# A change to a kernel

A Trainium2 kernel in raw Bass. Each change is traced through the code before it is run; then its result is given, and at the end why.

## The inputs

The reference program's inputs, by name, type and shape:

~~~text
x: float32 [8, 256, 256]
ctx_1024: float32 [8, 256, 256]
mask_BxS2_ff1: float32 [8, 256]
g_xattn: float32 [2]
g_ffn: float32 [2]
L0_ffn_Wg: float32 [256, 16]
L0_ffn_bg: float32 [16]
L0_ffn_W1: float32 [16, 256, 1024]
L0_ffn_b1: float32 [16, 1024]
L0_ffn_W2: float32 [16, 1024, 256]
L0_ffn_b2: float32 [16, 256]
L1_xattn_wq: float32 [256, 256]
L1_xattn_wk: float32 [256, 256]
L1_xattn_wv: float32 [256, 256]
L1_xattn_ln_gamma: float32 [256]
L1_xattn_ln_beta: float32 [256]
L1_xattn_dense_w: float32 [256, 256]
L1_xattn_dense_b: float32 [256]
L1_ffn_rn_g: float32 [256]
L1_ffn_rn_b: float32 [256]
L1_ffn_router_w: float32 [8, 256]
L1_ffn_router_b: float32 [8]
L1_ffn_ln_g: float32 [8, 256]
L1_ffn_ln_b: float32 [8, 256]
L1_ffn_w1: float32 [8, 256, 1024]
L1_ffn_b1: float32 [8, 1024]
L1_ffn_w2: float32 [8, 1024, 256]
L1_ffn_b2: float32 [8, 256]
~~~

## The kernel

This version passes the check below. Parts that the changes do not touch are left out, as marked.

~~~python
from contextlib import ExitStack
import numpy as np
import concourse.bass as bass
from concourse import mybir
F32, BF16, I32 = mybir.dt.float32, mybir.dt.bfloat16, mybir.dt.int32
ACT = mybir.ActivationFunctionType
ALU = mybir.AluOpType
AX = mybir.AxisListType
P = 128
B, S, D = 8, 256, 256
NT = B * S // P
H, DH = 16, 16
HU = 8
NU = 2 * B
TERMS = 6
KR = TERMS * DH
KM = KR + 3
BF16_ONES = float(np.array([0x3F803F80], np.uint32).view(np.float32)[0])
NEG = -1.0e30
class Unit:
    def __init__(self, c, reg=None):
        self.c, self.reg = c, reg
    def __add__(self, d):
        return Unit(self.c + d, self.reg)
    def __sub__(self, d):
        return Unit(self.c - d, self.reg)
    def times(self, a, b=0):
        return a * self.c + b if self.reg is None else self.reg * (4 * a) + (a * self.c + b)
    def over4(self, a, b=0):
        return a * (self.c // 4) + b if self.reg is None else self.reg * a + (a * (self.c // 4) + b)
    def tile(self):
        return 2 * (self.c // 2) if self.reg is None else self.reg * 4 + 2 * (self.c // 2)
    def turn(self, m, a):
        k = a * (self.c // m + 1)
        return k if self.reg is None else self.reg * (a * (4 // m)) + k
    def mod(self, m):
        return self.c % m
    def valid(self):
        return self.reg is not None or 0 <= self.c < NU
    def prepared(self):
        return self.reg is not None or 0 <= self.c <= NU
    def splits(self):
        if self.reg is None and self.c in SPLIT_AT:
            return [Unit(u) for u in SPLIT_AT[self.c]]
        return [self + 2] if (self + 2).prepared() else []
TICKS = {}
def wait(e, sem, value):
    if not isinstance(value, int):
        e.wait_ge(sem, value)
        if e.engine in TICKS:
            e.sem_inc(TICKS[e.engine], 1)
    elif value > 0:
        e.wait_ge(sem, value)
# ... lines 54 to 59 left out
NORM_GROUPS = ((0, 4), (4, 8), (8, 12), (12, 14), (14, 16))
ROOT_AT = {13: 0, 14: 1}
EARLY = 3 * GT
def over_units(e, step, first=-2, last=NU + 2):
    for n in range(first, LOOP_FROM):
        step(Unit(n))
    with e.Fori(0, LOOPS, 1) as i:
        for j in range(4):
            step(Unit(LOOP_FROM + j, i))
    for n in range(LOOP_FROM + 4 * LOOPS, last + 1):
        step(Unit(n))
def attention(nc, top, a, K):
    x_sb, ctx_sb, gates, identf = K["x"], K["ctx"], K["gates"], K["identf"]
    rows_ln, route = K["ln_b"], K["route"]
    x, ctx_in, g_x, g_f = a["x"], a["ctx_1024"], a["g_xattn"], a["g_ffn"]
    with ExitStack() as ctx:
        sb = lambda n, s, d: ctx.enter_context(nc.sbuf_tensor("a_" + n, s, d))
        ps = lambda n, s, d: ctx.enter_context(nc.psum_tensor(n, s, d))
# ... lines 78 to 85 stand in the diff
        parts = sb("parts", [P, 2, 6, S], BF16)
        res = sb("res", [P, 2 * S], F32)
        q6 = sb("q6", [P, 4, HU, S], BF16)
        k6 = sb("k6", [P, 4, HU, S], BF16)
        nm = sb("nm", [P, 2, HU, 2], F32)
        mres = sb("mres", [P, 2, HU], F32)
        mp = sb("mp", [P, 2, 2, 3, HU], BF16)
        mts = sb("mts", [3 * HU, 2, 2, P], BF16)
# ... lines 94 to 100 stand in the diff
        O = ps("O", [P, 512], F32)
        M = ps("M", [P, 512], F32)
        MT = M[0:3 * HU, 0:P].bitcast(BF16).rearrange("p (c t) -> p c t", c=2)
        s_x = [sem(f"s_x{i}") for i in range(len(GROUPS))]
        s_cx = [sem(f"s_cx{i}") for i in range(len(GROUPS))]
        s_g, s_tg = sem("s_g"), sem("s_tg")
        s_cst, s_ones = sem("s_cst"), sem("s_ones")
        s_st, s_rs, s_dv, s_mr = sem("s_st"), sem("s_rs"), sem("s_dv"), sem("s_mr")
        s_qn, s_cu, s_v, s_tt = sem("s_qn"), sem("s_cu"), sem("s_v"), sem("s_tt")
        s_p1, s_r1, s_p2, s_p3 = sem("s_p1"), sem("s_r1"), sem("s_p2"), sem("s_p3")
        s_scw = [sem(f"s_scw{i}") for i in range(2)]
        s_q6 = [sem(f"s_q6{i}") for i in range(4)]
# ... lines 113 to 119 stand in the diff
        xT_turned = [v[:].rearrange("p c t -> p (c t)").rearrange("p (a b t) -> p a b t", a=2, b=2) for v in S1]
        logits = M[:, 0:NT * E0].rearrange("p (t e) -> p t e", e=E0)
        route.place_banks(xT_turned, logits)
        def sync(e):
            def load(dst, src, i, s):
                t0, t1 = GROUPS[i]
                e.dma_start(dst[:, t0:t1, :], src.rearrange("b (c p) d -> p (b c) d", p=P)[:, t0:t1, :]).then_inc(s[i], 16)
            load(x_sb, x, 0, s_x)
# ... lines 128 to 132 left out
            load(x_sb, x, 1, s_x)
            load(ctx_sb, ctx_in, 2, s_cx)
            load(x_sb, x, 2, s_x)
            load(ctx_sb, ctx_in, 3, s_cx)
            def write_parts(u):
                wait(e, s_p3, u.times(2, 2))
                if u.reg is not None or u.c >= 4:
                    v = u - 4
                    wait(e, s_q6[v.mod(4)], v.over4(96, 96))
                for f in range(3):
                    e.dma_start(scr[u.mod(4), f].rearrange("d h s t -> h d (s t)"),
                                parts[:, u.mod(2), 2 * f:2 * f + 2, :].rearrange("p s t -> p (s t)")).then_inc(s_scw[u.mod(2)], 16)
            def read_heads(u):
                wait(e, s_s2, (u - 4).times(4, 4))
                cnt = 48 * (u.c // 2 + 1) if u.reg is None else u.reg * 96 + 48 * (u.c // 2 + 1)
                wait(e, s_scw[u.mod(2)], cnt)
                for r0, f0, nf in ((0, 0, 3), (3 * DH, 1, 2), (5 * DH, 2, 1)):
                    for s, dst in ((0, q6), (1, k6)):
                        ff = (0, 3 - f0) if s == 0 else (f0, 3)
                        e.dma_start(dst[r0:r0 + DH * nf, u.mod(4), :, :],
                                    scr[u.mod(4), ff[0]:ff[1], :, :, s, :].rearrange("f d h t -> (f d) h t")
                                    ).then_inc(s_q6[u.mod(4)], 16)
            def step(n):
                if n.reg is None and n.c == 13:
                    route.load(e, a)
                m = n - 1
                if m.valid():
                    wait(e, s_mte, m.times(1, 1))
                    e.dma_start(q6[KR:KM, m.mod(4), :, :],
                                mts[:, m.mod(2), :, :].rearrange("p c t -> p (c t)")).then_inc(s_m[m.mod(4)], 16)
                if n.reg is None and n.c == -2:
                    write_parts(Unit(0))
                    write_parts(Unit(1))
                    read_heads(Unit(0))
                elif n.reg is None and n.c == -1:
                    write_parts(Unit(2))
                    read_heads(Unit(1))
                    write_parts(Unit(3))
                    read_heads(Unit(2))
                    load(x_sb, x, 3, s_x)
                    load(x_sb, x, 4, s_x)
                elif n.reg is None and n.c == 0:
                    read_heads(Unit(3))
                    load(ctx_sb, ctx_in, 4, s_cx)
                elif n.reg is None and n.c == 1:
                    lin.load(e)
                    write_parts(Unit(4))
                elif n.reg is None and n.c == 2:
                    read_heads(Unit(4))
                else:
                    for u in n.splits():
                        write_parts(u)
                        read_heads(u)
            over_units(e, step, -2, NU)
            e.wait_ge(s_q6[NU % 4], 96 * (NU // 4 + 1))
            e.wait_ge(s_zr, 1)
            clear_rows(e, K["y0"], K)
        def pool(e):
            c = [0]
            def cst(ins):
                c[0] += 1
                ins.then_inc(s_cst, 1)
                e.wait_ge(s_cst, c[0])
            e.memset(mhalf[:], -0.5).then_inc(s_cst, 1)
            e.memset(x_sb[:, NT:, :], 0.0).then_inc(s_cst, 1)
            e.memset(ctx_sb[:, NT:, :], 0.0).then_inc(s_cst, 1)
            e.memset(rstd[:, NT:], 0.0).then_inc(s_cst, 1)
# ... lines 200 to 216 stand in the diff
            c[0] += 8
            def copy_ctx(n):
                wait(e, s_tt, (n - 2).times(1, 1))
                e.tensor_copy(cu[:, n.mod(2), :, :], ctx_sb[:, bass.ds(n.tile(), 2), P * n.mod(2):P * n.mod(2) + P]
                              ).then_inc(s_cu, 1)
# ... lines 222 to 225 left out
            def shift(g):
# ... lines 227 to 230 left out
                e.tensor_scalar(nmr[:, sl], nmr[:, sl], -1.0, None, ALU.mult).then_inc(s_nm, 1)
            def split(u):
                pr = parts[:, u.mod(2)]
                wait(e, s_r1, u.times(1, 1))
                e.tensor_copy(pr[:, 2:4, :].rearrange("p s t -> p (s t)"), res[:]).then_inc(s_p2, 1)
# ... lines 236 to 241 stand in the diff
            copy_ctx(Unit(0))
            def step(n):
                first = n.reg is None and n.c < 0
                if n.reg is None and n.c == -2:
                    copy_ctx(Unit(1))
# ... lines 247 to 261 left out
                if m.valid():
                    r = m.mod(2)
                    src = nm[:, r].rearrange("p h c -> p c h")
                    wait(e, s_mx, m.times(HU, HU))
                    wait(e, s_mt, (m - 2).times(1, 1))
                    e.tensor_copy(mp[:, r, :, 0, :], src).then_inc(s_mp, 1)
                    wait(e, s_mp, m.times(4, 1))
                    e.tensor_tensor(mres[:], src, mp[:, r, :, 0, :], ALU.subtract).then_inc(s_mp, 1)
                    wait(e, s_mp, m.times(4, 2))
# ... lines 271 to 276 stand in the diff
                if (n + 2).prepared() and not first and not (n.reg is None and n.c == 0):
                    copy_ctx(n + 3)
                if n.valid():
                    r = n.mod(4)
                    wait(e, s_pv, (n - 4).times(2, 3))
                    e.tensor_copy(v32[:, r, :, :, 0:DH],
                                  ctx_sb[:, bass.ds(n.tile(), 2), P * n.mod(2):P * n.mod(2) + P].rearrange(
                                      "p c (h d) -> p c h d", d=DH)).then_inc(s_v, 1)
# ... lines 285 to 287 left out
                if n.reg is None and n.c == 1:
                    split(Unit(4))
                if n.reg is None and n.c == 2:
                    e.wait_ge(s_cx[3], 16)
# ... lines 292 to 297 stand in the diff
            e.memset(K["tri"][:], 1.0).then_inc(s_zr, 1)
            e.memset(K["onesf"][:], 1.0).then_inc(s_zr, 1)
            e.wait_ge(s_zr, 4)
# ... lines 301 to 308 stand in the diff
                for c in range(2):
                    t = n.tile() + c
                    e.activation(qn[:, n.mod(2), c:c + 1, :], x_sb[:, bass.ds(t, 1), P * n.mod(2):P * n.mod(2) + P],
                                 ACT.Identity, bias=nmr[:, bass.ds(t, 1)], scale=rstd[:, bass.ds(t, 1)]).then_inc(s_qn, 1)
# ... lines 313 to 317 left out
            def exps(m, u):
                wait(e, s_s2, m.times(4, u + 1))
                wait(e, s_pv, (m - 1).times(2, u // 2 + 1))
                e.activation(pexp[:, u].rearrange("p a b t -> p (a b t)"),
                             S2[u % 2][:].rearrange("p a b t -> p (a b t)"), ACT.Exp).then_inc(s_e, 1)
            def first_parts(u):
                wait(e, s_tt, u.times(1, 1))
                if u.reg is not None or u.c >= 2:
                    v = u - 2
                    cnt = 48 * (v.c // 2 + 1) if v.reg is None else v.reg * 96 + 48 * (v.c // 2 + 1)
                    wait(e, s_scw[u.mod(2)], cnt)
                e.activation(parts[:, u.mod(2), 0:6:5, :], M[:].rearrange("p (s t) -> p s t", s=2),
                             ACT.Copy).then_inc(s_p1, 1)
            def maxima(w):
                wait(e, s_mt, w.times(1, 1))
                if w.reg is not None or w.c >= 2:
                    v = w - 2
                    wait(e, s_m[v.mod(4)], v.over4(16, 16))
                e.activation(mts[:, w.mod(2)], MT, ACT.Copy).then_inc(s_mte, 1)
            def beside(c):
# ... lines 338 to 341 left out
                if c == 1:
                    e.wait_ge(s_nm, 3)
# ... lines 344 to 349 left out
            def opening(c):
                copy = lambda o, i: e.activation(o, i, ACT.Copy)
                if c == -2:
# ... lines 353 to 356 left out
                    e.wait_ge(s_nm, 2)
# ... lines 358 to 367 left out
            def step(n):
                m, u = n - 2, n + 2
                first = n.reg is None and n.c < 0
                if first:
                    opening(n.c)
                if m.valid():
                    exps(m, 0)
                if n.reg is None and n.c == NU + 2:
                    route.keep_turned_scalar(e, 4)
                if (m - 1).valid():
                    evac(m - 1, 1)
                if n.reg is None and n.c in (0, 1):
                    beside(n.c)
                elif not first:
                    for v in n.splits():
                        first_parts(v)
                if (n - 1).valid() and not (n.reg is None and n.c == 1):
                    maxima(n - 1)
                if m.valid():
                    exps(m, 1)
                if m.valid():
                    exps(m, 2)
                    evac(m, 0)
                    exps(m, 3)
                if n.reg is None and n.c == 2:
                    e.wait_ge(s_nm, 5)
                if u.prepared() and not first and not (n.reg is None and n.c in (0, 1)):
                    normalise(n + 3)
            e.wait_ge(s_nm, 1)
            e.wait_ge(s_cst, 5)
# ... lines 398 to 401 left out
            over_units(e, step)
            route.keep_turned_scalar(e, 5)
        def vector(e):
            def shift(g):
                sl = slice(*GROUPS[g])
                e.wait_ge(s_rs, g + 1)
                e.scalar_tensor_tensor(nmr[:, sl], mv[:, sl, 0], -1.0, rstd[:, sl], ALU.mult, ALU.mult).then_inc(s_nm, 1)
            def statistics(g):
# ... lines 410 to 412 left out
                for t in range(t0, t1):
                    e.bn_stats(stats[:, t, :], x_sb[:, t, :]).then_inc(s_dv, 1)
# ... lines 415 to 418 left out
                e.tensor_scalar(vare[:, sl], mv[:, sl, 1], 1e-5, None, ALU.add).then_inc(s_st, 1)
            def residual(u):
                wait(e, s_p1, u.times(1, 1))
                wait(e, s_p3, (u - 1).times(2, 2))
                e.tensor_tensor(res[:].rearrange("p (s t) -> p s t", s=2), M[:].rearrange("p (s t) -> p s t", s=2),
                                parts[:, u.mod(2), 0:6:5, :], ALU.subtract).then_inc(s_r1, 1)
            def ones(r):
                e.memset(k6[KR:KM, r].rearrange("p h t -> p (h t)").bitcast(F32), BF16_ONES).then_inc(s_ones, 1)
            statistics(0)
            shift(0)
            def norm(m, g):
# ... lines 430 to 452 stand in the diff
                    norm(m - 1, 0)
                if n.valid():
                    heads(n, 0, 2)
                if n.reg is None:
                    rows_ahead(n.c)
                if n.valid():
                    heads(n, 2, 3)
                if n.reg is None and n.c == -2:
                    residual(Unit(0))
                    statistics(1)
                    residual(Unit(1))
                    ones(0)
                    ones(1)
                elif n.reg is None and n.c == -1:
                    residual(Unit(2))
                    ones(2)
                    residual(Unit(3))
                    ones(3)
                    statistics(2)
                elif not (n.reg is None and n.c == 1):
                    for v in n.splits():
                        residual(v)
                if n.valid():
                    heads(n, 3, 4)
                if (m - 1).valid():
                    norm(m - 1, 1)
                if n.reg is None and n.c in (1, 2):
                    statistics(n.c + 2)
                if n.valid():
                    heads(n, 4, 8)
                if n.reg is None and n.c == 1:
                    residual(Unit(4))
                if n.reg is None and n.c == 2:
                    e.wait_ge(s_tg, 2)
                if n.reg is None and n.c == NU:
                    route.keep_turned_vector(e, 0)
# ... lines 489 to 503 stand in the diff
                    rows_ln.take(e, GT + 2, 2 * GT)
                    rows_ln.variances(e, 1)
                if c == NU - 2:
                    rows_ln.shift(e, 0)
                    route.normalise(e, 0, GT)
                if c == NU - 1:
# ... lines 510 to 516 stand in the diff
                    route.keep_turned_vector(e, 1)
                    rows_ln.shift(e, 2)
                    route.normalise(e, 2 * GT, EARLY)
# ... lines 520 to 533 stand in the diff
                wait(e, s_mte, (u - 4).times(1, 1))
                wait(e, s_r1, u.times(1, 0))
                for s, src in ((0, qn), (1, cu)):
                    for c in range(2):
                        i = e.transpose(M[:, S * s + P * c:S * s + P * c + P], src[:, u.mod(2), c, :], identf[:])
                i.then_inc(s_tt, 1)
            def max_transposes(m):
                wait(e, s_mp, m.times(4, 4))
                wait(e, s_r1, (m + 3).times(1, 1) if (m + 3).prepared() else NU + 1)
                for c in range(2):
                    i = e.transpose(MT[:, c, :], mp[:, m.mod(2), c].rearrange("p f h -> p (f h)"), ident[:])
                i.then_inc(s_mt, 1)
            def pass1(n, h):
                r = n.mod(4)
                if h == 0:
                    wait(e, s_q6[r], n.over4(96, 96))
# ... lines 550 to 559 stand in the diff
                if u == 0:
                    wait(e, s_m[r], m.over4(16, 16))
                    if m.reg is None and m.c == 0:
                        e.wait_ge(s_ones, 4)
                wait(e, s_e, m.times(4, u - 1))
                for a in range(2):
                    h = 2 * u + a
                    for c in range(2):
# ... lines 568 to 574 stand in the diff
                wait(e, s_e, m.times(4, 2 * g + 2))
                wait(e, s_v, m.times(1, 1))
                wait(e, s_n, m.times(2, g))
                for c in range(2):
                    for j in range(4):
                        i = e.matmul(O[32 * j:32 * j + 32, 0:S], v32[:, m.mod(4), c, 4 * g + j, :],
                                     pexp[:, 2 * g + j // 2, j % 2, c, :], start=(c == 0), stop=(c == 1),
                                     skip_group_check=True)
# ... lines 583 to 588 left out
            def step(n):
                m = n - 2
                if n.reg is None and n.c == 2:
                    lin.tensor_free(e, IN_START)
                project = PROJECT_AT.get(n.c) if n.reg is None else None
                for u in range(4):
                    if u == 2 and (n - 1).valid():
                        max_transposes(n - 1)
                    if n.valid():
                        pass1(n, 2 * u)
                        pass1(n, 2 * u + 1)
                    if m.valid():
                        pass2(m, u)
                    if n.reg is None and n.c == NU + 2 and u == 0:
                        route.multiply(e, 2)
                    if u == 0 and (m - 1).valid():
                        values(m - 1, 1)
                    if u == (3 if n.reg is None and n.c == 1 else 0):
                        for i, v in enumerate(n.splits()):
                            split_transposes(v)
                            if project is not None and n.c < 0 and project[i][1] > project[i][0]:
                                lin.project(e, *project[i], turned, product, s_cx)
                    if project is not None and n.c >= 0 and u // 2 < project[1] - project[0]:
                        t = project[0] + u // 2
                        if u % 2 == 0:
                            lin.turn(e, t, turned, s_cx)
                        else:
                            lin.multiply(e, t, product)
                    if u == 1 and (m - 1).valid():
                        out_transposes(m - 1, 1)
                    if u == 2 and m.valid():
                        values(m, 0)
                    if n.reg is None and n.c >= NU:
                        router(n.c - NU, u)
                    if u == 3 and m.valid():
                        out_transposes(m, 0)
            def router(step, u):
                if step == 0 and u == 1:
                    e.wait_ge(s_mx, HU * NU)
                    route.turn(e, 0)
                if step == 0 and u == 3:
                    route.turn(e, 1)
                if step == 1:
                    route.turn(e, 2 + u)
                if step == 1 and u == 2:
                    e.wait_ge(s_mte, NU)
                    route.multiply(e, 0)
                if step == 1 and u == 3:
                    route.multiply(e, 1)
            over_units(e, step)
            e.wait_ge(s_q6[NU % 4], 96 * (NU // 4 + 1))
        return Head(sync, tensor, scalar, vector, pool, None)
class Chain:
    def __init__(self, e, sem, count=0):
        self.e, self.sem, self.count = e, sem, count
# ... lines 644 to 660 left out
class RowNorm:
    def __init__(self, sem, name, x_sb, tmp, eps=1e-5):
        self.stats, self.mv, self.vare, self.mhalf, self.rstd, self.nmr = tmp
        self.x, self.eps = x_sb, eps
        self.s_st, self.s_mv, self.s_var, self.s_rs, self.s_nm = (
            sem(name + n) for n in ("_stats", "_mv", "_var", "_rstd", "_nmr"))
    def cols(self, g):
        return slice(*NORM_GROUPS[g])
# ... lines 669 to 671 left out
    def variances(self, e, g):
        e.wait_ge(self.s_st, NORM_GROUPS[g][1])
        for t in range(*NORM_GROUPS[g]):
            e.bn_aggr(self.mv[:, t, :], self.stats[:, t, :]).then_inc(self.s_mv, 1)
        e.wait_ge(self.s_mv, NORM_GROUPS[g][1])
        e.tensor_scalar(self.vare[:, self.cols(g)], self.mv[:, self.cols(g), 1], self.eps, None, ALU.add).then_inc(self.s_var, 1)
    def root(self, e, g):
        e.wait_ge(self.s_var, g + 1)
        e.tensor_tensor(self.rstd[:, self.cols(g)], self.vare[:, self.cols(g)], self.mhalf[:, self.cols(g)],
                        ALU.pow).then_inc(self.s_rs, 1)
    def shift(self, e, g):
        e.wait_ge(self.s_rs, g + 1)
        e.scalar_tensor_tensor(self.nmr[:, self.cols(g)], self.mv[:, self.cols(g), 0], -1.0, self.rstd[:, self.cols(g)],
                               ALU.mult, ALU.mult).then_inc(self.s_nm, 1)
COPIED_BY_SCALAR = (4, 5, 7)
class Router:
# ... lines 688 to 704 left out
    def normalise(self, e, first, end):
        e.wait_ge(self.norm.s_nm, 1 + max(g for g, (t0, _) in enumerate(NORM_GROUPS) if t0 <= first))
        for t in range(first, end):
            e.tensor_scalar(self.xn[:, t, :], self.K["x"][:, t, :], self.norm.rstd[:, t:t + 1], self.norm.nmr[:, t:t + 1],
                            ALU.mult, ALU.add).then_inc(self.s_ln, 1)
    def normalise_scalar(self, e, first, end):
        e.wait_ge(self.norm.s_nm, 1 + max(g for g, (t0, _) in enumerate(NORM_GROUPS) if t0 <= first))
# ... lines 712 to 746 left out
def first_max(c, e, lg, ne, mx, w, wm, oh, iw):
    sh = [P, NT, ne]
    c(e.tensor_reduce(mx, lg, axis=AX.X, op=ALU.max))
    c(e.tensor_tensor(w, lg, mx.unsqueeze(2).to_broadcast(sh), ALU.is_equal))
    c(e.tensor_tensor(w, w, iw, ALU.mult))
    c(e.tensor_reduce(wm, w, axis=AX.X, op=ALU.max))
# ... lines 753 to 756 left out
def prefix_counts(e, counts, oh, ne, tri, ones):
    i = e.matmul(counts.rearrange("p t e -> p (t e)"), tri[:], oh[:].rearrange("p t e -> p (t e)"),
                 start=True, stop=True)
    for t in range(NT - 1):
        n = NT - 1 - t
        i = e.matmul(counts[:, t + 1:NT, :], ones[:], oh[:, t:t + 1, :].to_broadcast([P, n, ne]),
                     start=False, stop=True, skip_group_check=True)
# ... lines 764 to 772 left out
def expert_tiles(nc, sem, pre, K, tiles, rows_dram, y_dram, table, func, cols, load, load_small, side, head, banks):
# ... lines 774 to 777 left out
    with ExitStack() as ctx:
        sb = lambda n, s, d: ctx.enter_context(nc.sbuf_tensor(pre + n, s, d))
# ... lines 780 to 795 left out
        with nc.Block() as block:
# ... lines 797 to 887 left out
            def _(e):
# ... lines 889 to 893 left out
                def out(n):
# ... lines 895 to 898 left out
                    e.tensor_tensor(yo[:, n % YR], Y[n % 2][:, 0:D], b2b[:, n % 4], ALU.add).then_inc(s_y, 1)
# ... lines 900 to 911 left out
            def _(e):
                def fetch(n):
                    r = n % GR
                    wait(e, s_t, n - GR + 1)
                    e.indirect_dma_start(rows[:, r], None, rows_dram, bass.IndirectOffsetOnAxis(ap=table[:, n, 0:1], axis=0),
                                         bounds_check=TOK - 1, oob_is_err=False).then_inc(s_rw[r], 16)
                def store(n):
                    wait(e, s_y, n + 1)
                    e.indirect_dma_start(y_dram, bass.IndirectOffsetOnAxis(ap=table[:, n, 1:2], axis=0), yo[:, n % YR],
# ... lines 921 to 933 left out
def top2_tiles(nc, sem, K, table, cols, load, load_small, out, s_gt, head, banks):
# ... lines 935 to 938 left out
    with ExitStack() as ctx:
        sb = lambda n, s: ctx.enter_context(nc.sbuf_tensor("e1_" + n, s, F32))
# ... lines 941 to 955 left out
        with nc.Block() as block:
# ... lines 957 to 1035 left out
            def _(e):
                def evac(n):
# ... lines 1038 to 1041 left out
                    for k in range(2):
                        i = e.tensor_scalar(rT[:, r, k, :], T[r][:, P * k:P * k + P], col[:, n % 4, NJ + k:NJ + k + 1],
                                            col[:, n % 4, NJ + 2 + k:NJ + 3 + k], ALU.mult, ALU.add)
                    i.then_inc(s_te, 1)
                def result(n):
# ... lines 1047 to 1051 left out
                    e.tensor_tensor(yo[:, r], Y[n % 2][:, 0:D], b2b[:, n % 4], ALU.add).then_inc(s_b, 1)
# ... lines 1053 to 1065 left out
            def _(e):
                outs = out.rearrange("b s d -> (b s) d")
                by = lambda n, i: bass.IndirectOffsetOnAxis(ap=table[:, n, i:i + 1], axis=0)
# ... lines 1069 to 1077 left out
                def add_rows(n):
# ... lines 1079 to 1081 left out
                    e.indirect_dma_start(outs, by(n, 2), yo[:, n % YR], None, bounds_check=TOK - 1, oob_is_err=False,
                                         compute_op=ALU.add).then_inc(s_os[n % YR], 16)
# ... lines 1084 to 1100 left out
def number_rows(e, place, part, ttile, k, s):
    for dst, pattern, base, mul in ((place, [[1, P]], 0, 0), (part, [[0, NT]], 0, 1), (ttile, [[1, NT]], k * NT, 0)):
        e.iota(dst[:], pattern=pattern, base=base, channel_multiplier=mul, allow_small_or_imprecise_dtypes=True).then_inc(s, 1)
# ... lines 1104 to 1141 left out
def list_table(c, e, table, lists, n, f, ii, s_tab):
    used, part, tile = (lists[:, n * i:n * i + n] for i in range(3))
    c(e.tensor_copy(f[:, 0, :], part))
    c(e.scalar_tensor_tensor(f[:, 0, :], tile, float(P), f[:, 0, :], ALU.mult, ALU.add))
    c(e.tensor_copy(ii, f[:, 0, :]))
    e.tensor_scalar(table[:, :, 0], ii, TOK - 1, None, ALU.bitwise_and).then_inc(s_tab, 1)
    c(e.scalar_tensor_tensor(f[:, 1, :], used, -float(SKIP), f[:, 0, :], ALU.mult, ALU.add))
    e.tensor_scalar(table[:, :, 1], f[:, 1, :], float(SKIP), None, ALU.add).then_inc(s_tab, 1)
def switch_layer(nc, sem, a, K, before):
    gates, route = K["gates"], K["route"]
    with ExitStack() as ctx:
        sb = lambda n, s, d: ctx.enter_context(nc.sbuf_tensor("b_" + n, s, d))
# ... lines 1154 to 1159 left out
        with ExitStack() as c2:
# ... lines 1161 to 1205 left out
            def route_pool(e):
                before.pool(e)
                e.iota(route.iw[:], pattern=[[-1, E0]], base=E0, channel_multiplier=0,
# ... lines 1209 to 1265 left out
            def route_vector(e):
# ... lines 1267 to 1271 left out
                c(e.tensor_tensor(lg[:], route.logits, route.bg[:].unsqueeze(1).to_broadcast([P, NT, E0]), ALU.add))
# ... lines 1273 to 1280 left out
                c(e.tensor_reduce(pos, w[:], axis=AX.X, op=ALU.add))
# ... lines 1282 to 1286 left out
                c(e.tensor_reduce(se, ex[:], axis=AX.X, op=ALU.add))
# ... lines 1288 to 1291 left out
            def load(e, n, second, dst, s, free):
                free()
                load_w0(e, a, n, second, dst, s)
            def load_small(e, n, col, s_col, b2, s_b2):
                e.dma_start(col, b1T[:, bass.ds(n.times(NJ), NJ)]).then_inc(s_col, 16)
                e.dma_start(b2, a["L0_ffn_b2"][bass.ds(n.times(1), 1), :].to_broadcast([P, D])).then_inc(s_b2, 16)
            expert_tiles(nc, sem, "e0_", K, E0, K["rows"], K["y0"], table, ACT.Relu, NJ, load, load_small, lin,
                         Head(route_sync, route_tensor, route_scalar, route_vector, route_pool, stored, late=late), banks)
def load_w0(e, a, n, second, dst, s):
    if second:
        src = a["L0_ffn_W2"].rearrange("e (j p) d -> p (e j) d", p=P)[:, bass.ds(n.times(NJ), NJ), :]
    else:
        src = a["L0_ffn_W1"].rearrange("e (k p) f -> p (e k) f", p=P)[:, bass.ds(n.times(2), 2), :]
    e.dma_start(dst, src).then_inc(s, 16)
# ... lines 1306 to 1308 left out
class KeysValues:
# ... lines 1310 to 1357 left out
        sb = lambda n, s: ctx.enter_context(nc.sbuf_tensor("kv_" + n, s, F32))
        self.headm, self.mask = sb("headm", [P, HU]), sb("mask", [P, HW])
        self.bd = sb("bd", [P, B, 2, HW])
    def head_mask(self, e):
        c, headm, mask = Chain(e, self.s_hm), self.headm, self.mask
        c(e.memset(headm[:], 1.0))
        c(e.affine_select(out=headm[:], in_=headm[:], compare_op=ALU.is_ge, fill=0.0, base=0,
                          pattern=[[-DH, HU]], channel_multiplier=1))
        c(e.affine_select(out=headm[:], in_=headm[:], compare_op=ALU.is_ge, fill=0.0, base=DH - 1,
                          pattern=[[DH, HU]], channel_multiplier=-1))
        c(e.tensor_copy(mask[:, 0:P].rearrange("p (h d) -> p h d", d=DH),
                        headm[:].unsqueeze(2).to_broadcast([P, HU, DH])))
# ... lines 1370 to 1392 left out
        sb = lambda n, s: ctx.enter_context(nc.sbuf_tensor("kv_" + n, s, F32))
# ... lines 1394 to 1463 left out
    def centre(self, e, means):
# ... lines 1465 to 1468 left out
        for i, (w, parts) in enumerate(((self.wq, P), (self.wd, P), (self.db, 1))):
            m = self.mean[0:parts, 2 * i:2 * i + (2 if parts > 1 else 1)]
            c(e.tensor_reduce(m, w[:], axis=AX.X, op=ALU.add))
            c(e.tensor_scalar(m, m, -1.0 / D, None, ALU.mult))
            if parts > 1:
                for k in range(2):
                    c(e.tensor_scalar(w[:, k, :], w[:, k, :], m[:, k:k + 1], None, ALU.add))
            else:
                c(e.tensor_scalar(w[:], w[:], m, None, ALU.add))
# ... lines 1478 to 1485 left out
    def complete(self, e, t):
# ... lines 1487 to 1493 left out
        for i in range(2):
            e.wait_ge(self.s_kf, 5 * t + 2 + i)
            e.scalar_tensor_tensor(self.tk[:, r, D * i:D * i + D], self.tk[:, r, D * i:D * i + D], self.rs[:, r, i:i + 1],
                                   self.bet[:], ALU.mult, ALU.add).then_inc(self.s_kf, 1)
        e.wait_ge(self.s_kf, 5 * t + 4)
        e.tensor_scalar(self.key[:, t, :], self.tk[:, r, 0:D], 0.0, EPS_K, ALU.max, ALU.add).then_inc(self.s_kz, 1)
# ... lines 1500 to 1536 left out
def linear_attention(nc, sem, a, K, out, states):
    x_sb, gates, lin = K["x"], K["gates"], K["lin"]
    wq, wd, db, gam, bet = lin.wq, lin.wd, lin.db, lin.gam, lin.bet
    with ExitStack() as ctx:
        sb = lambda n, s, d=F32: states.enter_context(nc.sbuf_tensor("c_" + n, s, d))
# ... lines 1542 to 1563 left out
        flat = nc.dram_tensor("c_flat", [B, H, S, DH], F32, kind="Internal").ap()
# ... lines 1565 to 1572 left out
        s_ds, s_rz, s_zi, s_zz, s_zt, s_ze, s_lg, s_lge = (
            sem("c_" + n) for n in ("ds", "rz", "zi", "zz", "zt", "ze", "lg", "lge"))
# ... lines 1575 to 1577 left out
        (s_cst, s_gb, s_db, s_kv, s_bd, s_ad, s_tx, s_xe, s_u, s_bn, s_rc, s_ap, s_qt, s_qe, s_rl, s_at, s_z, s_an, s_ot, s_oe,
# ... lines 1579 to 1585 left out
        def sync(e):
# ... lines 1587 to 1598 left out
            for b in range(B):
                for t in (2 * b, 2 * b + 1):
                    e.wait_ge(s_an, t + 1)
                    e.dma_start(flat[b, :, P * (t % 2):P * (t % 2) + P, :].rearrange("h n d -> n h d"),
                                att[:, t % 4, :].rearrange("p (h d) -> p h d", d=DH)).then_inc(s_fl[b % 2], 16)
                e.wait_ge(s_fl[b % 2], 32 * (b // 2 + 1))
                for t in (2 * b, 2 * b + 1):
                    wait(e, s_ot, t - 3)
                    e.dma_start(mixed[:, t % 4, :],
                                flat[b].rearrange("h (r i) d -> (h r) (i d)", i=DH)[P * (t % 2):P * (t % 2) + P, :]
                                ).then_inc(s_mi[t % 4], 16)
            store_rows(e, out.rearrange("b s d -> (b s) d"), x_sb, K["s_kept"], ready=lambda g: e.wait_ge(s_x2, GT * g + GT))
            store_rows(e, K["rows"], z, K["s_kept"], ready=lambda g: e.wait_ge(s_zz, GT * g + GT))
        def pool(e):
            c = Chain(e, s_cst)
# ... lines 1614 to 1625 left out
            def rectified(t):
# ... lines 1627 to 1629 left out
                e.tensor_scalar(qr[:, r], qT[:, r], 0.0, EPS_K, ALU.max, ALU.add).then_inc(s_rl, 1)
            def scaled(t):
# ... lines 1632 to 1635 left out
                e.tensor_tensor(dn[:, r], dn[:, r], bet[:], ALU.add).then_inc(s_gm, 1)
                e.wait_ge(s_gm, 2 * t + 2)
                e.tensor_tensor(x_sb[:, t, :], x_sb[:, t, :], dn[:, r], ALU.add).then_inc(s_x2, 1)
            def columns():
                e.wait_ge(s_cl, 2)
                for dst, r0, n in ((0, R_B1, NJ), (NJ, R_G, 2), (NJ + 2, R_B, 2)):
                    e.tensor_copy(top["par"][:, :, dst:dst + n], colT[:, r0:r0 + n * E1].rearrange("p (e n) -> p e n", n=n))
                for k in range(2):
                    for dst, r0 in ((wr, R_RG), (wb, R_RB)):
                        i = e.tensor_scalar(dst[:, k, :], colT[:, R_W + k:R_RG:2], colT[:, r0 + k:r0 + k + 1], None, ALU.mult)
# ... lines 1646 to 1653 left out
        def tensor(e):
            def key_values(b):
                lin.state(e, b, banks[b % 2], s_kv)
            def turn_x(t):
                e.wait_ge(s_ad, t + 1)
                wait(e, s_xe, t)
                for k in range(2):
                    i = e.transpose(TX[:, P * k:P * k + P], x_sb[:, t, P * k:P * k + P], K["identf"][:])
# ... lines 1662 to 1701 left out
            def router_bias():
                e.wait_ge(s_wr, 1)
                e.wait_ge(s_cst, 4)
# ... lines 1705 to 1746 left out
        def scalar(e):
            e.wait_ge(s_cst, 4)
# ... lines 1749 to 1763 left out
            def root(t):
                e.wait_ge(s_vq, t + 1)
                e.activation(rs[:, t % 2], rs[:, t % 2], ACT.Sqrt, bias=eps[:, 0:1]).then_inc(s_sq, 1)
# ... lines 1767 to 1784 left out
            for i in range(END):
# ... lines 1786 to 1789 left out
                if 0 <= i - 2 < NT:
                    root(i - 2)
# ... lines 1792 to 1806 left out
        def vector(e):
# ... lines 1808 to 1810 left out
            def add_expert(t):
# ... lines 1812 to 1814 left out
                e.scalar_tensor_tensor(x_sb[:, t, :], y0[:, t, :], K["gk0"][:, t:t + 1], x_sb[:, t, :], ALU.mult, ALU.add
                                       ).then_inc(s_ad, 1)
            def measure_x(t):
                e.wait_ge(s_ad, t + 1)
                e.bn_stats(st[:, t % 4, 0, :], x_sb[:, t, :]).then_inc(s_bn, 1)
            def measure(t):
# ... lines 1821 to 1830 left out
                e.scalar_tensor_tensor(rs[:, r], mvx[:, r, 1:2], EPS_LN, mvu[:, r, 1:2], ALU.mult, ALU.add).then_inc(s_vq, 1)
# ... lines 1832 to 1837 left out
            def divide(t):
# ... lines 1839 to 1842 left out
                e.tensor_scalar(zr[:, r], AT[:, :, P:HW], EPS_K, None, ALU.add).then_inc(s_z, 1)
# ... lines 1844 to 1846 left out
                e.tensor_tensor(att[:, t % 4, :].rearrange("p (h g d) -> p h g d", h=2, d=DH),
                                AT[:, :, 0:P].rearrange("p h (g d) -> p h g d", d=DH),
                                zr[:, r].unsqueeze(3).to_broadcast([P, 2, HU, DH]), ALU.mult).then_inc(s_an, 1)
# ... lines 1850 to 1856 left out
            def measure_z(t):
                e.wait_ge(s_x2, t + 1)
                e.bn_stats(std[:, t, :], x_sb[:, t, :]).then_inc(s_ds, 1)
                e.wait_ge(s_ds, 2 * t + 1)
                e.bn_aggr(mvd[:, t, :], std[:, t, :]).then_inc(s_ds, 1)
            def normalise(t):
# ... lines 1863 to 1865 left out
                e.tensor_scalar(z[:, t, :], x_sb[:, t, :], mvd[:, t, 0:1], rd[:, t], ALU.subtract, ALU.mult).then_inc(s_zz, 1)
            for i in range(END):
# ... lines 1868 to 1886 left out
                if i == 8:
                    e.wait_ge(s_raw, 16 * 7)
                    e.wait_ge(s_rbm, 1)
                    e.tensor_tensor(rbw[:], DNB[0][:, 0:E1], rb[:], ALU.add).then_inc(s_rb, 1)
# ... lines 1891 to 1896 left out
            e.tensor_tensor(top["lg"][:], LG, rbw[:].unsqueeze(1).to_broadcast([P, NT, E1]), ALU.add).then_inc(s_lge, 1)
            e.wait_ge(s_lge, 1)
        return Head(sync, tensor, scalar, vector, pool, None)
def top2_layer(nc, sem, a, K, out, before):
    x_sb, gates = K["x"], K["gates"]
    par, lg = K["top"]["par"], K["top"]["lg"]
    with ExitStack() as ctx:
        sb = lambda n, s, d=F32: ctx.enter_context(nc.sbuf_tensor("d_" + n, s, d))
# ... lines 1905 to 1910 left out
        def entry(e, n, k, top):
            return e.value_load(etab[0:1, k, bass.ds(n.times(1), 1)], min_val=0, max_val=top)
        def load(e, n, second, dst, s, free):
            x, new = entry(e, n, 0, E1 - 1), entry(e, n, 1, 1)
            if second:
                src = a["L1_ffn_w2"].rearrange("e (j p) d -> p (e j) d", p=P)[:, bass.ds(x * NJ, NJ), :]
            else:
                src = a["L1_ffn_w1"].rearrange("e (k p) f -> p (e k) f", p=P)[:, bass.ds(x * 2, 2), :]
            free()
            e.dma_start(dst, src, **({} if n.reg is None and n.c < 2 else {"cond": new})).then_inc(s, 16)
        def load_small(e, n, col, s_col, b2, s_b2):
            x = entry(e, n, 0, E1 - 1)
            e.dma_start(col, par[:, bass.ds(x, 1), :]).then_inc(s_col, 16)
            e.dma_start(b2, a["L1_ffn_b2"][bass.ds(x, 1), :].to_broadcast([P, D])).then_inc(s_b2, 16)
# ... lines 1925 to 1930 left out
        with ExitStack() as c2:
# ... lines 1932 to 1970 left out
            def route_pool(e):
                before.pool(e)
                e.iota(iw[:], pattern=[[0, NT], [-1, E1]], base=E1, channel_multiplier=0,
                       allow_small_or_imprecise_dtypes=True).then_inc(s_io, 1)
                for dst, pattern, base, mul in ((sf, [[P, HALF], [P * HALF, 2], [0, E1 - 1]], 0, 0), (slots, [[1, HALF], [HALF, 2]], 0, 0),
                                                (part, [[0, NT]], 0, 1), (ttile[0], [[1, NT]], 0, 0), (ttile[1], [[1, NT]], NT, 0),
                                                (place, [[1, P], [0, PG]], 0, 0)):
                    e.iota(dst[:], pattern=pattern, base=base, channel_multiplier=mul,
# ... lines 1979 to 2012 left out
            def route_vector(e):
# ... lines 2014 to 2017 left out
                tf, endt, base, one8 = (t8[:, i, :] for i in range(4))
                sh = [P, NT, E1]
                first_max(c, e, lg[:], E1, m1, w[:], wm, oh[0], iw[:])
                c(e.scalar_tensor_tensor(lg[:], oh[0], -3.0e38, lg[:], ALU.mult, ALU.add))
                first_max(c, e, lg[:], E1, m2, w[:], wm, oh[1], iw[:])
                c(e.tensor_tensor(both[:], oh[0], oh[1], ALU.add))
                c(e.memset(one8, 1.0))
                c(e.memset(es[:, 1, 0:2], 1.0))
                with nc.allow_low_precision("counts of at most 16"):
                    c(e.tensor_reduce(asum[:], both[:].rearrange("p t e -> p e t"), axis=AX.X, op=ALU.add))
# ... lines 2028 to 2033 left out
                c(e.tensor_scalar(i8[:, 0, :], G[:, 256:256 + E1], float(P - 1), None, ALU.add))
                c(e.tensor_scalar(i8[:, 1, :], i8[:, 0, :], -P, None, ALU.bitwise_and))
                c(e.tensor_copy(tf, i8[:, 1, :]))
                c(e.tensor_tensor_scan(endt, one8, tf, 0.0, ALU.mult, ALU.add))
                c(e.tensor_tensor(base, endt, tf, ALU.subtract))
                c(e.tensor_tensor(cb[:], Cv, base.unsqueeze(1).to_broadcast(sh), ALU.add))
                c(e.tensor_tensor(sg[:], sf[:, 0:SLOTS, :], endt[:, 0:E1 - 1].unsqueeze(1).to_broadcast([P, SLOTS, E1 - 1]),
                                  ALU.is_ge))
                c(e.tensor_reduce(es[:, 0, :], sg[:], axis=AX.X, op=ALU.add))
# ... lines 2043 to 2046 left out
                c(e.tensor_reduce(s1[:], w2[:], axis=AX.X, op=ALU.add))
# ... lines 2048 to 2050 left out
                c(e.scalar_tensor_tensor(spos[:], stl[:], -float(P), s1[:], ALU.mult, ALU.add))
# ... lines 2052 to 2063 left out
                c(e.tensor_scalar(pp, ed, 1.0, None, ALU.add))
# ... lines 2065 to 2091 left out
def program(nc, a, out):
    with ExitStack() as ctx:
        sb = lambda n, s, d: ctx.enter_context(nc.sbuf_tensor(n, s, d))
        sem = lambda n: ctx.enter_context(nc.semaphore(n))
        K = {"x": sb("x_sb", [P, NT + 2, D], F32), "ctx": sb("ctx_sb", [P, NT + 2, D], F32),
# ... lines 2097 to 2149 left out
~~~

## The check

Each version is built for the chip and then run in the instruction-level simulator with its race detector on. The run must end, and the outputs must be finite and agree with the reference within bounds. A version can fail by a data race, a semaphore race, a deadlock, NaN or inf, wrong values, a read of memory that it has not written, or a refusal by the build. The simulator fills memory that was never written with NaN and refuses most reads of bytes that still belong to an earlier tile.

## Change 1, to the kernel above

~~~diff
--- before.py
+++ after.py
@@ -78,8 +78,9 @@
         sem = top
         stats, mv, vare, mhalf, rstd, nmr = K["ln"]
         ident = sb("ident", [P, P], BF16)
-        low = sb("low", [P, P], BF16)
-        upp = sb("upp", [P, P], BF16)
+        band = sb("band", [P, 3, P], BF16)
+        upp, low = band[:, 0], band[:, 2]
+        bands = [band[:, 1:3].rearrange("p a t -> p (a t)"), band[:, 0:2].rearrange("p a t -> p (a t)")]
         qn = sb("qn", [P, 2, 2, P], F32)
         cu = sb("cu", [P, 2, 2, P], F32)
         v32 = sb("v32", [P, 4, 2, HU, 32], F32)
@@ -94,7 +95,7 @@
         pexp = sb("pexp", [P, 4, 2, 2, S], F32)
         ot = sb("ot", [P, S], F32)
         rz = sb("rz", [P, 2, 4], F32)
-        on = sb("on", [P, 2, 4 * DH], F32)
+        on = sb("on", [P, 2, 2, 4 * DH], F32)
         scr = nc.dram_tensor("scr", [4, 3, DH, HU, 2, S], BF16, kind="Internal").ap()
         S1 = [ps(f"S1{i}", [P, 2, S], F32) for i in range(2)]
         S2 = [ps(f"S2{i}", [P, 2, 2, S], F32) for i in range(2)]
@@ -113,7 +114,7 @@
         s_m = [sem(f"s_m{i}") for i in range(4)]
         s_s1, s_mx, s_mp, s_mt, s_mte = sem("s_s1"), sem("s_mx"), sem("s_mp"), sem("s_mt"), sem("s_mte")
         s_s2, s_e, s_pv, s_oe, s_ot, s_n = (sem(n) for n in ("s_s2", "s_e", "s_pv", "s_oe", "s_ot", "s_n"))
-        s_xw, s_zr, s_nm = sem("s_xw"), sem("s_zr"), sem("s_nm")
+        s_xw, s_xa, s_zr, s_nm = sem("s_xw"), sem("s_xa"), sem("s_zr"), sem("s_nm")
         lin = K["lin"]
         turned = [O[:, 0:S], S2[1][:, 1].rearrange("p c t -> p (c t)")[:, 0:S]]
         product = [S2[0][:, i].rearrange("p c t -> p (c t)") for i in range(2)]
@@ -200,17 +201,16 @@
             e.memset(nmr[:, NT:], 0.0).then_inc(s_cst, 1)
             e.memset(identf[:], 0.0).then_inc(s_cst, 1)
             e.memset(ident[:], 0.0).then_inc(s_cst, 1)
-            e.memset(low[:], 0.0).then_inc(s_cst, 1)
-            e.memset(upp[:], 0.0).then_inc(s_cst, 1)
+            e.memset(band[:], 0.0).then_inc(s_cst, 1)
             e.memset(v32[:], 0.0).then_inc(s_cst, 1)
-            c[0] = 10
-            e.wait_ge(s_cst, 10)
+            c[0] = 9
+            e.wait_ge(s_cst, 9)
             for m in (identf, ident):
                 e.affine_select(out=m[:], in_=m[:], compare_op=ALU.not_equal, fill=1.0, base=0,
                                 pattern=[[-1, P]], channel_multiplier=1).then_inc(s_cst, 1)
-            e.affine_select(out=low[:], in_=low[:], compare_op=ALU.is_ge, fill=NEG, base=0,
+            e.affine_select(out=low, in_=low, compare_op=ALU.is_ge, fill=NEG, base=0,
                             pattern=[[-1, P]], channel_multiplier=1).then_inc(s_cst, 1)
-            e.affine_select(out=upp[:], in_=upp[:], compare_op=ALU.is_ge, fill=NEG, base=0,
+            e.affine_select(out=upp, in_=upp, compare_op=ALU.is_ge, fill=NEG, base=0,
                             pattern=[[1, P]], channel_multiplier=-1).then_inc(s_cst, 1)
             for r in range(4):
                 e.memset(v32[:, r, :, :, DH:DH + 1], 1.0).then_inc(s_cst, 1)
@@ -236,6 +236,12 @@
                 wait(e, s_p2, u.times(1, 1))
                 e.tensor_tensor(pr[:, 4, :], res[:, 0:S], pr[:, 2, :], ALU.subtract).then_inc(s_p3, 1)
                 e.tensor_tensor(pr[:, 1, :], res[:, S:2 * S], pr[:, 3, :], ALU.subtract).then_inc(s_p3, 1)
+            def add_out(m, g):
+                wait(e, s_n, m.times(2, g + 1))
+                c0 = P * m.mod(2) + 4 * DH * g
+                xs = x_sb[:, bass.ds(m.tile(), 2), c0:c0 + 4 * DH]
+                e.tensor_tensor(xs, xs, on[:, g], ALU.add).then_inc(s_xa, 1)
+            e.memset(on[:], 0.0).then_inc(s_xa, 2)
             rsqrt(0)
             e.wait_ge(s_cst, c[0])
             e.wait_ge(s_cx[0], 16)
@@ -271,6 +277,8 @@
                     e.tensor_copy(mp[:, r, :, 1, :], mres[:]).then_inc(s_mp, 1)
                     wait(e, s_mp, m.times(4, 3))
                     e.tensor_tensor(mp[:, r, :, 2, :], mres[:], mp[:, r, :, 1, :], ALU.subtract).then_inc(s_mp, 1)
+                if (n - 3).valid():
+                    add_out(n - 3, 0)
                 if not first and not (n.reg is None and n.c == 1):
                     for u in n.splits():
                         split(u)
@@ -292,6 +300,8 @@
                     e.wait_ge(s_cx[4], 16)
                 if n.reg is None and n.c in ROOT_AT:
                     rows_ln.root(e, ROOT_AT[n.c])
+                if (n - 3).valid():
+                    add_out(n - 3, 1)
             over_units(e, step, -2, NU)
             e.memset(K["zeros"][:], 0.0).then_inc(s_zr, 1)
             e.memset(K["onesb"][:], 1.0).then_inc(s_zr, 1)
@@ -301,8 +311,13 @@
             e.affine_select(out=K["tri"][:], in_=K["tri"][:], compare_op=ALU.is_gt, fill=0.0, base=0,
                             pattern=[[1, P]], channel_multiplier=-1).then_inc(s_zr, 1)
             e.wait_ge(s_zr, 5)
-            for g in range(2, len(NORM_GROUPS)):
-                rows_ln.root(e, g)
+            add_out(Unit(NU - 2), 0)
+            add_out(Unit(NU - 2), 1)
+            rows_ln.root(e, 2)
+            add_out(Unit(NU - 1), 0)
+            add_out(Unit(NU - 1), 1)
+            rows_ln.root(e, 3)
+            rows_ln.root(e, 4)
         def scalar(e):
             def normalise(n):
                 wait(e, s_tt, (n - 2).times(1, 1))
@@ -430,23 +445,24 @@
                 tr = O[:, 0:S].rearrange("p (c h w) -> p c h w", c=2, w=32)
                 wait(e, s_ot, m.times(2, g + 1))
                 e.reciprocal(rz[:], tr[:, :, :, DH]).then_inc(s_xw, 1)
-                wait(e, s_xw, m.times(4, 2 * g + 1))
-                e.scalar_tensor_tensor(on[:].rearrange("p c (h d) -> p (c h) d", d=DH),
+                wait(e, s_xw, m.times(2, g + 1))
+                wait(e, s_xa, m.times(2, g + 1))
+                e.scalar_tensor_tensor(on[:, g].rearrange("p c (h d) -> p (c h) d", d=DH),
                                        O[:, 0:S].rearrange("p (a w) -> p a w", w=32)[:, :, 0:DH],
                                        gates[:, 2:3],
                                        rz[:].rearrange("p c (h o) -> p (c h) o", o=1).to_broadcast([P, 8, DH]),
                                        ALU.mult, ALU.mult).then_inc(s_n, 1)
-                wait(e, s_n, m.times(2, g + 1))
-                c0 = P * m.mod(2) + 4 * DH * g
-                xs = x_sb[:, bass.ds(m.tile(), 2), c0:c0 + 4 * DH]
-                e.tensor_tensor(xs, xs, on[:], ALU.add).then_inc(s_xw, 1)
             def heads(n, a, b):
                 for h in range(a, b):
                     wait(e, s_s1, n.times(HU, h + 1))
                     if h == 0:
                         wait(e, s_mp, (n - 2).times(4, 4))
-                    e.tensor_reduce(nm[:, n.mod(2), h, :], S1[h % 2][:], axis=AX.X, op=ALU.max, negate=True
-                                    ).then_inc(s_mx, 1)
+                    if n.reg is None and n.c == 0 and h == 0:
+                        e.wait_ge(s_cst, 17)
+                    for c in range(2):
+                        i = e.tensor_tensor_reduce(S1[h % 2][:, c, :], S1[h % 2][:, c, :], bands[c], -1.0, 3.0e38, ALU.add, ALU.min,
+                                                   nm[:, n.mod(2), h, c:c + 1])
+                    i.then_inc(s_mx, 1)
             def step(n):
                 m, u = n - 2, n + 2
                 if (m - 1).valid():
@@ -489,15 +505,15 @@
                 if n.reg is None and n.c == NU + 1:
                     route.keep_turned_vector(e, 2)
                     route.keep_turned_vector(e, 3)
-                    e.wait_ge(s_xw, 56)
+                    e.wait_ge(s_xa, 30)
                     rows_ln.take(e, EARLY, EARLY + 2)
                     rows_ln.variances(e, 3)
             def rows_ahead(c):
                 if c == NU - 5:
-                    e.wait_ge(s_xw, 16)
+                    e.wait_ge(s_xa, 10)
                     rows_ln.take(e, 0, GT)
                 if c == NU - 4:
-                    e.wait_ge(s_xw, 32)
+                    e.wait_ge(s_xa, 18)
                     rows_ln.variances(e, 0)
                     rows_ln.take(e, GT, GT + 2)
                 if c == NU - 3:
@@ -510,7 +526,7 @@
                     rows_ln.shift(e, 1)
                     route.normalise(e, GT, 2 * GT)
                 if c == NU:
-                    e.wait_ge(s_xw, 48)
+                    e.wait_ge(s_xa, 26)
                     rows_ln.take(e, 2 * GT, EARLY)
                     rows_ln.variances(e, 2)
                 if c == NU + 1:
@@ -520,14 +536,15 @@
                 if c == NU + 2:
                     rows_ln.shift(e, 3)
                     route.normalise(e, EARLY, EARLY + 2)
-            over_units(e, step)
-            e.wait_ge(s_xw, 4 * NU)
+            for n in range(-2, NU + 3):
+                step(Unit(n))
+            e.wait_ge(s_xa, 2 * NU + 2)
             rows_ln.take(e, EARLY + 2, NT)
             rows_ln.variances(e, 4)
             route.keep_turned_vector(e, 6)
             rows_ln.shift(e, 4)
         def tensor(e):
-            e.wait_ge(s_cst, 18)
+            e.wait_ge(s_cst, 17)
             def split_transposes(u):
                 wait(e, s_qn, u.times(2, 2))
                 wait(e, s_cu, u.times(1, 1))
@@ -550,10 +567,7 @@
                 wait(e, s_mx, n.times(HU, h - 1))
                 for c in range(2):
                     dst = S1[h % 2]
-                    e.matmul(dst[:, c, :], q6[0:KR, r, h, P * c:P * c + P], k6[0:KR, r, h, :], start=True, stop=True)
-                    o = 1 - c
-                    i = e.matmul(dst[:, c, P * o:P * o + P], ident[:], (low if c == 0 else upp)[:],
-                                 start=False, stop=True, skip_group_check=True)
+                    i = e.matmul(dst[:, c, :], q6[0:KR, r, h, P * c:P * c + P], k6[0:KR, r, h, :], start=True, stop=True)
                 i.then_inc(s_s1, 1)
             def pass2(m, u):
                 r = m.mod(4)
@@ -568,7 +582,7 @@
                         o = 1 - c
                         e.matmul(S2[u % 2][:, a, c, :], k6[0:KM, r, h, P * c:P * c + P], q6[0:KM, r, h, :],
                                  start=True, stop=True)
-                        i = e.matmul(S2[u % 2][:, a, c, P * o:P * o + P], ident[:], (low if c == 0 else upp)[:],
+                        i = e.matmul(S2[u % 2][:, a, c, P * o:P * o + P], ident[:], low if c == 0 else upp,
                                      start=False, stop=True, skip_group_check=True)
                 i.then_inc(s_s2, 1)
             def values(m, g):
~~~

### Trace

1. The diff, in order.
   - `low`/`upp` become views of `band` [P,3,P] BF16, and `bands` holds two 256-wide windows of it.
   - `on` gains a `g` axis.
   - A new semaphore `s_xa` is added.
   - The pool constants drop by one memset, so the counts become 9 and then 17.
   - `add_out(m, g)` is new on pool and takes over the add into `x_sb`. `on` is memset with an increment of 2 on `s_xa`.
   - Pool calls `add_out(n - 3, 0)` and `add_out(n - 3, 1)` inside its step. After the loop it runs units 14 and 15, interleaved with `root(2)`, `root(3)` and `root(4)`.
   - Vector: `norm` loses the add and gains a wait on `s_xa`, and `s_xw` goes to 2 per unit. `heads` uses `tensor_tensor_reduce` over S1 and `bands`. The waits before `rows_ln.take` move to `s_xa`, and the units are unrolled.
   - Tensor: the wait becomes 17, pass 1 loses its mask matmul, and pass 2 uses the views.

2. Mask windows. `band` is [upp, zero, low].
   - `bands[0]` = `band[:, 1:3]` = [zero, low]. The old c=0 mask put `low` at columns 128..255, which matches.
   - `bands[1]` = `band[:, 0:2]` = [upp, zero]. The old c=1 mask put `upp` at columns 0..127, which matches.
   - The middle third stays 0 from `e.memset(band[:], 0.0)`. Layouts agree.

3. `s_cst` count. The memsets are mhalf, x_sb, ctx_sb, rstd, nmr, identf, ident, band and v32, which is 9. Two selects for the identities, two for the bands and four ones-columns add 8, giving 17. Pool's `c[0]` is 9 + 8 = 17. Tensor waits 17, and vector waits 17 before its first read of `bands`. Scalar's `e.wait_ge(s_cst, 5)` still covers the first five, whose order is unchanged. This closes.

4. Operands of the new reduce. `S1[h % 2][:, c, :]` is fp32 PSUM, read and rewritten in place, and `bands[c]` is bf16 SBUF. That is one PSUM input and a 4-byte PSUM write, both allowed by the Trainium skill's PSUM page.
   - Read as scale -1.0 with ALU.add and then ALU.min, the accumulator is min(-(s + mask)) = -max(s + mask). That is what the negated max gave. The seed 3.0e38 exceeds the masked 1.0e30.
   - The argument order of the builder is not printed, so this rests on the natural reading.

5. S1 ordering. Does PE overwrite a bank that vector is still rewriting? `wait(e, s_mx, n.times(HU, h - 1))` demands head h-2 complete, and `s_mx` rises only on the c=1 reduce. Vector waits `s_s1` for both halves. With start=True on both matmuls of a 2 KiB bank, the c=1 clear touches only bits, and nothing accumulates in pass 1 now. The later router reuse waits `HU * NU` on `s_mx`. Closed.

6. `s_xa` values in steady state. The memset gives 2 and each `add_out` adds 1, so `add_out(m, g)` leaves 2m+g+3.
   - `norm(m, g)` waits 2m+g+1, which is the add of unit m-1 with the same g, so `on[:, g]` is free.
   - For m=0 the waits are 1 and 2, met by the memset.
   - For m=7, g=1 the wait is 16 = 2 + 14, with unit 6 complete.
   - The Trainium skill's quick reference gives compute increments as 1. Whether an increment of 2 is refused is not settled by the printed code.

7. `s_xa` before the row statistics. Units 0..3 cover tiles 0..3, needing 2 + 8 = 10. Units through 7 need 18, through 11 need 26, through 13 need 30, and all need 34. The constants 10, 18, 26, 30 and `2 * NU + 2` agree.

8. `x_sb` hazards. Could pool change rows that statistics or `qn` still reads? `add_out(0, 0)` waits `s_n` ≥ 1, and `norm(0, 0)` runs at vector step 3, after the last `statistics` call at step 2. The qn read of unit m feeds the transposes that lead to `s_ot` and then `s_n`. Ordered.

9. `s_xw`. `norm` now increments it once, so after unit m, group g it is 2m+g+1, equal to the wait. The only printed waits on 16, 32, 48, 56 and `4 * NU` are the ones replaced. Consistent.

10. In-loop order of pool against vector.
    - Pool step 13 does `add_out(10, 0)`, then `root(0)`, then `add_out(10, 1)`. `root(0)` needs `s_var` 1 from vector step 12.
    - Vector step 12 waits `s_xa` 18, supplied by `add_out(7, 1)` at pool step 10.
    - Vector step 14 calls `shift(0)`, needing `s_rs` 1 from pool step 13. The preceding add there needs `s_n` 21, from `norm(10, 0)` at vector step 13. No cycle.
    - Pool step 14 with `root(1)` and vector step 15 have the same shape and close.

11. Tail on pool. `over_units(e, step, -2, NU)` ends at n=16 with `add_out(13, 1)`. The order that follows is:
    - `add_out(Unit(NU - 2), 0)`: waits `s_n` ≥ 2·14+1 = 29;
    - `add_out(Unit(NU - 2), 1)`: waits `s_n` ≥ 30;
    - `rows_ln.root(e, 2)`: waits `s_var` ≥ 3, then raises `s_rs` to 3.

    The question is whether vector can reach `s_n` = 30 without `s_rs` = 3.

12. Tail on vector. At n=16, `rows_ahead(16)` waits `s_xa` 26 (pool step 14) and runs `variances(e, 2)`, so `s_var` reaches 3. At that step `norm(13, 0)` and `norm(13, 1)` bring `s_n` to 28.
    - At n=17, m=15 and m-1=14. The step opens with `norm(m - 1, 0)`, that is `norm(14, 0)`. Its `s_xa` wait is 29, met by `add_out(13, 0)` at pool step 16. `s_n` becomes 29.
    - `heads(n, 0, 2)` is skipped because 17 is not valid.
    - Then comes `rows_ahead(n.c)` with c = NU + 1: `route.keep_turned_vector(e, 1)`, then `rows_ln.shift(e, 2)`.
    - `shift` begins `e.wait_ge(self.s_rs, g + 1)`, that is `s_rs` ≥ 3.
    - `norm(m - 1, 1)`, the 30th increment of `s_n`, stands below it in the same step, after `heads(n, 3, 4)`.

13. Testing the cycle. Vector waits for `s_rs` = 3, and its next `s_n` increment lies behind that wait. Pool waits at `add_out(14, 1)` for `s_n` = 30, and `root(2)` lies behind that wait.
    - The printed increments of `s_n` come only from `norm`, one each: units 0..13 give 28 and `norm(14, 0)` gives 29.
    - The printed `root` calls are `ROOT_AT` = {13: 0, 14: 1} and the tail, so `s_rs` stands at 2.
    - In the passing code, `root(2)` followed the `s_zr` work with no wait on unit 14, and so could release vector.
    - Each engine has one instruction stream, and the Trainium skill's PSUM page calls the VectorE and GpSimdE queues strict FIFO, so neither can step past its wait. The cycle holds on every schedule.

14. Remaining places. The rest of the tail would be fine alone: `root(3)` after `add_out(15, 1)` raises the same question at vector step 18. There `rows_ahead(18)` runs `shift(3)` (`s_rs` ≥ 4) before `norm(15, 1)`, while pool needs `s_n` = 32 before `root(3)`. So the opening claim of this step is wrong: that is a second cycle of the same kind, reached only if the first were absent. Pass 2's views `low` and `upp` are plain bf16 [P, P] operands, unchanged in content.

15. Weighing. Masks, counts, S1 reuse and `x_sb` ordering close. The increment of 2 and the builder's reduce signature are the only unsettled points, and nothing printed shows a refusal. The certain fault is vector at step 17 inside `shift(e, 2)` against pool in `add_out(Unit(NU - 2), 1)`. The forecast is a hang near the end of the attention phase.

Verdict before the run: it deadlocks (chance of passing: 4 in 100).

### Result

The version deadlocked.

~~~text
DeadlockException: Deadlock detected!
simulate(): machine quiescent with 55 timeline(s) still parked — deadlock:
  core 0 I-1952: parked on SemWait { wait: SyncWait { sync_type: semaphore, id: 191, ant_name: Some("s_n"), wait_mode: sem_ge_imm, wait_value: Some(30), wait_reg: None }, receive_overhead_ns: 29 }
  core 0 I-3288: parked on SemWait { wait: SyncWait { sync_type: semaphore, id: 188, ant_name: Some("s_pv"), wait_mode: sem_ge_imm, wait_value: Some(31), wait_reg: None }, receive_overhead_ns: 4 }
  core 0 I-338: parked on SemWait { wait: SyncWait { sync_type: semaphore, id: 139, ant_name: Some("b_ln"), wait_mode: sem_ge_imm, wait_value: Some(12), wait_reg: None }, receive_overhead_ns: 0 }
  core 0 I-4301: parked on SemWait { wait: SyncWait { sync_type: semaphore, id: 136, ant_name: Some("b_ln_rstd"), wait_mode: sem_ge_imm, wait_value: Some(3), wait_reg: None }, receive_overhead_ns: 7 }
[cut]
~~~

## Trying a fix

Steps 11 to 13 found this fault. The parked `s_n` wait for 30 is pool in `add_out(Unit(NU - 2), 1)`; the parked `b_ln_rstd` wait for 3 is vector in `shift(e, 2)`. Step 14's twin needs the same cure: each root must precede its unit's second add.

~~~diff
--- before.py
+++ after.py
@@ -313,9 +313,9 @@
             e.wait_ge(s_zr, 5)
             add_out(Unit(NU - 2), 0)
+            rows_ln.root(e, 2)
             add_out(Unit(NU - 2), 1)
-            rows_ln.root(e, 2)
             add_out(Unit(NU - 1), 0)
+            rows_ln.root(e, 3)
             add_out(Unit(NU - 1), 1)
-            rows_ln.root(e, 3)
             rows_ln.root(e, 4)
         def scalar(e):
~~~

`root(2)` now needs only `s_n` 29 and `s_var` 3, both raised before `shift(e, 2)`. `root(3)` needs `s_n` 31 and `s_var` 4, both raised before `shift(e, 3)`. The additions keep their order, so no `s_xa` count moves. What remains is what the hang hid: a race on a left-out line, or wrong values from the new reduce. The patch itself brings little risk. Chance of passing: 80 in 100.

The patched version passed the check.

The run confirms that the two moved roots remove the hang and that the rest passes; the patched version was not run on a chip. It cures the fault and gives up nothing of the change. The run did not test the two moves apart. "is pool" says too much: tensor's `values(15, 0)` also waits for `s_n` 30. "each root" is too wide: `root(4)` rightly follows both adds, since Vector waits for them before `variances(4)`.

## Why change 1 failed

The deciding rule is that an engine runs its own stream in order, so a wait holds back every later increment of that engine. Before the change, the printed lines of Pool's tail called its roots with no wait on `s_n` for units 14 and 15 ahead of them, because Vector did those additions itself.

A chip would hang too (not run): the waits are in the program, and the PSUM page of the Trainium skill calls both queues strict FIFO.

The trace in hindsight. Steps 12 and 13 decided it, and their counts recount correctly. Step 14 opens with "The rest of the tail would be fine alone", which is false; the step itself withdraws it. The second cycle is real in the code, but no run shows it: the failing version stopped at the first, and the patched version has neither. Step 13's "no wait on unit 14" is true only of `s_n`: Pool's loop also waits on `s_mx` for each unit's maxima, which Vector supplies before step 17.

Step 4 rested on a guessed argument order for `tensor_tensor_reduce`, and step 6 left the increment of 2 open. The failing version was built and run, so neither was refused, and the patched version passed with both lines unchanged, which supports the guessed reading in the simulator.

To carry over. When work that waits on another engine is moved onto a queue that also feeds that engine, list for each added wait the increment that meets it. Check, in the peeled tail too, that this increment does not stand behind a wait on something later in the same queue.
